# A change to a kernel

A Trainium2 kernel in Tile. Each change is traced through the code before it is run; then its result is given, and at the end why.

## The inputs

From the reference program:

~~~python
kernel_name = 'mk_prb_d2_jaxref_r8_40acb0'
~~~

The reference program's inputs, by name, type and shape:

~~~text
L0_attn_x: float32 [4, 512, 128]
L0_attn_W_disp: float32 [128, 256]
L0_attn_W_val: float32 [128, 128]
L0_attn_rel_pos_emb: float32 [64, 16]
L0_attn_W_strain: float32 [16, 16]
L0_attn_W_pos: float32 [16, 16]
L0_attn_W_bond: float32 [16, 1]
L0_attn_W_dmg: float32 [16, 16]
L0_attn_b_dmg: float32 [16]
L0_attn_W_dmg_out: float32 [16, 1]
L0_attn_b_dmg_out: float32 [1]
L0_attn_W_cproj: float32 [128, 128]
L0_ffn_scale: float32 [128]
L0_ffn_gate_w: float32 [16, 128]
L0_ffn_gate_b: float32 [16]
L0_ffn_mlp1_w: float32 [16, 256, 128]
L0_ffn_mlp1_b: float32 [16, 256]
L0_ffn_mlp2_w: float32 [16, 128, 128]
L0_ffn_mlp2_b: float32 [16, 128]
L1_attn_w_qkv: float32 [128, 384]
L1_attn_w_out: float32 [128, 128]
L1_ffn_rw1: float32 [128, 512]
L1_ffn_rb1: float32 [512]
L1_ffn_rw2: float32 [512, 8]
L1_ffn_rb2: float32 [8]
L1_ffn_W1: float32 [8, 128, 512]
L1_ffn_b1: float32 [8, 512]
L1_ffn_W2: float32 [8, 512, 128]
L1_ffn_b2: float32 [8, 128]
~~~

## The kernel

This version passes the check below. Parts that the changes do not touch are left out, as marked.

~~~python
import math
from contextlib import ExitStack
import concourse.bass as bass
import concourse.tile as tile
# ... lines 5 to 10 stand in the diff
PSUM = bass.MemoryType.PSUM
P = 128
B, T, C = 4, 512, 128
NT = B * T // P
TPB = T // P
H = 16
BD = 16
WIN = 64
PADW = T + 4
BW = 192
# ... lines 21 to 32 stand in the diff
    for name, n in CONST_COLS.items():
        offs[name] = (at, at + n)
        at += n
    return offs, at
def shape_constants():
    import numpy as np
    p = np.arange(P)
    m = np.arange(P)
    d8 = 4 * (p // 64) + p % 4
    parts = {
        "ident": np.eye(P),
        "hmask": p[:, None] // BD == np.arange(8)[None, :],
        "mask8": np.where(np.arange(8)[None, :] < d8[:, None], MASKED, 0.0),
        "lt16": np.broadcast_to(np.tril(np.ones((E0, E0)), -1)[None], (P, E0, E0)),
# ... lines 47 to 52 stand in the diff
    )
def woven(*tracks):
    live = [[g, n, 0] for g, n in tracks]
    while live:
        t = min(live, key=lambda v: (v[2] + 1) / v[1])
        t[2] += 1
        if next(t[0], "end") == "end" or t[2] == t[1]:
            live.remove(t)
        yield
def weave(*tracks):
    for _ in woven(*tracks):
        pass
@with_exitstack
def two_layers(ctx: ExitStack, tc: tile.TileContext, w: dict, consts: bass.AP, out: bass.AP):
    nc = tc.nc
    keep = ctx.enter_context(tc.tile_pool(name="keep", bufs=1))
    small = ctx.enter_context(tc.tile_pool(name="small", bufs=2))
    ps_acc = ctx.enter_context(tc.tile_pool(name="ps_acc", bufs=1, space=PSUM))
    ps_f = ctx.enter_context(tc.tile_pool(name="ps_f", bufs=2, space=PSUM))
    dram = ctx.enter_context(tc.tile_pool(name="dram", bufs=1, space=bass.MemoryType.DRAM))
    def bank():
        return ps_f.tile([P, 512], FP, tag="f", name="bank")
    def accbank():
        return ps_acc.tile([P, 512], FP, tag="acc", name="accbank")
    x1 = keep.tile([P, NT, C], FP, name="x1")
    x_in = w["L0_attn_x"].rearrange("b (t p) c -> p b t c", p=P)
    def load_row(b):
        nc.sync.dma_start(out=x1[:, b * TPB:(b + 1) * TPB, :], in_=x_in[:, b])
    load_row(0)
    offs, ncols = const_offsets()
    cst = keep.tile([P, ncols], FP, name="cst")
    nc.scalar.dma_start(out=cst, in_=consts)
    def c_(name):
        return cst[:, offs[name][0]:offs[name][1]]
    ident = c_("ident")
    w_disp = keep.tile([C, H * BD], FP, name="w_disp")
    nc.scalar.dma_start(out=w_disp, in_=w["L0_attn_W_disp"])
    bonds = keep.tile([BD, 35], FP, name="bonds")
    nc.sync.dma_start(out=bonds[:, 0:16], in_=w["L0_attn_W_strain"])
    nc.sync.dma_start(out=bonds[:, 16:32], in_=w["L0_attn_W_dmg"])
    nc.sync.dma_start(out=bonds[:, 32:33], in_=w["L0_attn_W_bond"])
    nc.sync.dma_start(out=bonds[:, 33:34], in_=w["L0_attn_W_dmg_out"])
    nc.sync.dma_start(out=bonds[:, 34:35], in_=w["L0_attn_b_dmg"][:, None])
    b_out = keep.tile([P, 1], FP, name="b_out")
    nc.sync.dma_start(out=b_out, in_=w["L0_attn_b_dmg_out"].partition_broadcast(P))
    w_pos = keep.tile([BD, BD], FP, name="w_pos")
# ... lines 99 to 108 stand in the diff
    nc.sync.dma_start(out=b1_0, in_=w["L0_ffn_mlp1_b"])
    gate_b = keep.tile([P, E0], FP, name="gate_b")
    nc.sync.dma_start(out=gate_b, in_=w["L0_ffn_gate_b"].partition_broadcast(P))
    w_val = keep.tile([C, C], FP, name="w_val")
    nc.sync.dma_start(out=w_val, in_=w["L0_attn_W_val"])
    b2_0 = keep.tile([E0, C], FP, name="b2_0")
    nc.sync.dma_start(out=b2_0, in_=w["L0_ffn_mlp2_b"])
    for b in range(1, B):
        load_row(b)
    w_cproj = keep.tile([C, C], FP, name="w_cproj")
    nc.sync.dma_start(out=w_cproj, in_=w["L0_attn_W_cproj"])
    rw2 = keep.tile([P, 4, E1], FP, name="rw2")
# ... lines 121 to 128 stand in the diff
    nc.vector.memset(top, 0.5 * ALPHA * LIMIT)
    pst = bank()
    nc.tensor.matmul(pst[:, 0:35], c_("rep")[:BD, :], bonds, start=True, stop=True)
    brep = keep.tile([P, 35], FP, name="brep")
    nc.scalar.copy(brep, pst[:, 0:35])
    hmask = c_("hmask")
    blocks = keep.tile([P, 2, P], FP, name="blocks")
    place = keep.tile([P, 2, 35], FP, name="place")
    nc.vector.memset(place, 0.0)
    for kind in range(2):
        nc.vector.tensor_tensor(
            blocks[:, kind, :].rearrange("p (h d) -> p h d", h=8),
            brep[:, None, kind * 16:(kind + 1) * 16].to_broadcast([P, 8, 16]),
            hmask[:, :, None].to_broadcast([P, 8, 16]),
            ALU.mult,
        )
        nc.vector.tensor_scalar_mul(place[:, kind, 3:35:4], hmask, brep[:, 32 + kind:33 + kind])
    b_dmg = brep[:, 34:35]
    w_posrep = keep.tile([BD, 8, BD], FP, name="w_posrep")
    nc.vector.tensor_copy(w_posrep, w_pos[:, None, :].to_broadcast([BD, 8, BD]))
    pst = bank()
    nc.tensor.transpose(pst[:BD, 0:WIN], rel, ident[:WIN, :WIN])
    relT = keep.tile([BD, WIN], FP, name="relT")
    nc.scalar.copy(relT, pst[:BD, 0:WIN])
    pst = bank()
    nc.tensor.matmul(pst[:, 0:WIN], w_posrep.rearrange("k h d -> k (h d)"), relT, start=True, stop=True)
    posb = keep.tile([P, WIN], FP, name="posb")
    nc.scalar.copy(posb, pst[:, 0:WIN])
    def layernorm(b, dst, pin=False):
        mv = small.tile([P, TPB, 2], FP, tag="mv", name="mv")
        for i in range(TPB):
            st = small.tile([P, 6], FP, tag="st", name="st")
            ins = nc.vector.bn_stats(st, x1[:, b * TPB + i, :])
# ... lines 162 to 165 left out
        for i in range(TPB):
            nc.vector.tensor_scalar(
                dst[:, i, :], x1[:, b * TPB + i, :], mv[:, i, 0:1], rs[:, i:i + 1],
                ALU.subtract, ALU.mult,
            )
    def inv_sqrt(src, scale):
        sd = small.tile([P, TPB], FP, tag="sd", name="sd")
        nc.scalar.activation(sd, src, AF.Sqrt, bias=eps, scale=scale)
        rs = small.tile([P, TPB], FP, tag="rs", name="rs")
        nc.vector.reciprocal(rs, sd)
        return rs
    def transposed(src):
        pt = bank()
# ... lines 179 to 185 stand in the diff
        other = g[:, :, None, :].to_broadcast(shape)
        own = g[:, :, :, None].to_broadcast(shape)
        gt4 = gt.rearrange("p t (a b) -> p t a b", a=n)
        eq4 = eq.rearrange("p t (a b) -> p t a b", a=n)
        nc.vector.tensor_tensor(gt4, other, own, ALU.is_gt)
        nc.vector.tensor_tensor(eq4, other, own, ALU.is_equal)
        nc.vector.tensor_tensor(eq, eq, less[:, None, :].to_broadcast([P, TPB, n * n]), ALU.mult)
# ... lines 193 to 199 stand in the diff
        nc.scalar.activation(dst, dst, AF.Exp)
        nc.vector.tensor_tensor(dst, dst, rank, ALU.mult)
        nc.vector.tensor_reduce(mx, dst, AX.X, ALU.add)
        nc.vector.reciprocal(mx, mx)
        nc.vector.tensor_tensor(dst, dst, mx[:, :, None].to_broadcast([P, TPB, n]), ALU.mult)
    def route_rows(pool, route, n, store, scale):
        pt = bank()
        for i in range(TPB):
            nc.tensor.transpose(pt[:n, i * P:(i + 1) * P], route[:, i, :], ident)
        rT = pool.tile([n, T], FP, tag=f"rT{n}", name="rT", bufs=1)
        nc.scalar.copy(rT, pt[:n, :])
        rs = rT
        if scale != 1.0:
            rs = pool.tile([n, T], FP, tag=f"rs{n}", name="rs", bufs=1)
            nc.scalar.mul(rs, pt[:n, :], scale)
        nc.sync.dma_start(out=store, in_=rs)
        return rT
    def rows_of(b):
        return x1[:, b * TPB:(b + 1) * TPB, :].rearrange("p t c -> p (t c)")
    def add_rows(b, py):
        nc.vector.tensor_tensor(rows_of(b), rows_of(b), py, ALU.add)
    chain = ctx.enter_context(tc.tile_pool(name="chain", bufs=2))
    wp = ctx.enter_context(tc.tile_pool(name="wp", bufs=2))
    xT = keep.tile([C, B * T], FP, name="xT")
    ROW = 8 * T
# ... lines 225 to 231 stand in the diff
        nc.gpsimd.memset(va[i][:, :, 8:9], 1.0)
    def band_values(b, valn):
        o = chain.tile([P, TPB, C], FP, tag="o", name="o", bufs=1)
        for st in range(TPB):
            f = wp.tile([P, 8, P], FP, tag="f", name="f")
            for dq in range(2):
                for dd in range(4):
                    at = by_t.offset + (dq * 64 + dd) * ROW + st * P + 4 * dq + dd
                    nc.sync.dma_start(
                        out=f[dq * 64 + dd:(dq + 1) * 64:4],
                        in_=bass.AP(by_t.tensor, at, [[4 * ROW, H], [T + 8, 8], [1, P]]),
                    )
            yield
            g = wp.tile([P, H, WIN], FP, tag="g", name="g", bufs=1)
            for half in range(2):
                pt = bank()
                for i in range(4):
                    nc.tensor.transpose(pt[:, i * P:(i + 1) * P], f[:, 4 * half + i, :], ident)
                nc.scalar.copy(
                    g[:, :, 32 * half:32 * half + 32].rearrange("p h (q d) -> p q h d", d=4),
                    pt.rearrange("p (q h d) -> p q h d", h=H, d=4),
                )
            rows = by_s[st * P:(st + 1) * P, :]
            nc.sync.dma_start(out=rows.rearrange("s (h c) -> s h c", h=H)[:, :, 0:WIN], in_=g)
            v = va[st % 2]
            nc.scalar.copy(v[:, :, 0:8], valn[:, st, :].rearrange("p (h e) -> p h e", e=8))
            yield
            wbs = []
            for half in range(2):
                wb = wp.tile([P, 8, BW], FP, tag="w", name="wb")
                wbs.append(wb)
                for own in (True, False)[:1 + (st > 0)]:
                    s = st if own else st - 1
                    n = P if own else BW - P
                    at = by_s.offset + s * P * H * BW + half * 8 * BW + (0 if own else P)
# ... lines 267 to 272 left out
            for half in range(2):
                wb = wbs[half]
                for g4 in range(2 * half, 2 * half + 2):
                    for own in (True, False)[:1 + (st > 0)]:
                        for hh in range(4):
                            h = g4 * 4 + hh
                            at = acc[hh * 32:hh * 32 + 32, g4 * P:(g4 + 1) * P]
                            if own:
                                nc.tensor.matmul(
                                    at, va[st % 2][:, h, :], wb[:, h % 8, 0:P], start=True, stop=(st == 0)
                                )
                            else:
                                nc.tensor.matmul(
                                    at[:, 0:BW - P], va[(st - 1) % 2][:, h, :], wb[:, h % 8, P:BW],
                                    start=False, stop=True,
                                )
            avs = chain.tile([P, 4, P], FP, tag="avs", name="avs", bufs=1)
            nc.scalar.copy(avs.rearrange("p g t -> p (g t)"), acc)
            yield
            pt = transposed(avs)
            pt3 = pt.rearrange("p (h e) -> p h e", h=H)
            rd = small.tile([P, H, 1], FP, tag="rd0", name="rd")
            nc.vector.reciprocal(rd, pt3[:, :, 8:9])
            nc.vector.tensor_tensor(
                o[:, st, :].rearrange("p (h e) -> p h e", h=H), pt3[:, :, 0:8],
                rd.to_broadcast([P, H, 8]), ALU.mult,
            )
            yield
        pt = transposed(o)
        oT = chain.tile([C, T], FP, tag="avs", name="oT", bufs=1)
        nc.scalar.copy(oT, pt)
        yield
        py = bank()
        for t in range(TPB):
            nc.tensor.matmul(py[:, t * P:(t + 1) * P], oT[:, t * P:(t + 1) * P], w_cproj, start=True, stop=True)
# ... lines 308 to 337 stand in the diff
        for i in range(TPB):
            for c in range(4):
                nc.tensor.matmul(
                    pg[:, i * E1:(i + 1) * E1], hs[c][:, i * P:(i + 1) * P], rw2[:, c, :],
                    start=(c == 0), stop=(c == 3),
                )
        scores = small.tile([P, TPB, E1], FP, tag="scores1", name="scores1")
        nc.vector.tensor_tensor(
# ... lines 346 to 388 stand in the diff
    with ExitStack() as l0:
        prep = l0.enter_context(tc.tile_pool(name="prep", bufs=1))
        hold = l0.enter_context(tc.tile_pool(name="hold0", bufs=2))
        zp = l0.enter_context(tc.tile_pool(name="zp", bufs=4))
        lp = l0.enter_context(tc.tile_pool(name="lp", bufs=1))
        ap_ = l0.enter_context(tc.tile_pool(name="ap", bufs=2))
        fp = l0.enter_context(tc.tile_pool(name="fp", bufs=2))
        ps_l = l0.enter_context(tc.tile_pool(name="ps_l", bufs=2, space=PSUM))
        ps_g = l0.enter_context(tc.tile_pool(name="ps_g", bufs=3, space=PSUM))
# ... lines 398 to 406 left out
        merged = lp.tile([C, 2, 2, P], FP, name="merged")
        for hg in range(2):
            pt = bank()
            nc.tensor.transpose(pt[:, 0:P], w_disp[:, hg * P:(hg + 1) * P], ident)
            wdT = prep.tile([P, P], FP, tag="wdT", name="wdT")
            nc.scalar.copy(wdT, pt[:, 0:P])
            pm = bank()
            for kind in range(2):
                nc.tensor.matmul(pm[:, kind * P:(kind + 1) * P], wdT, blocks[:, kind, :], start=True, stop=True)
            nc.scalar.copy(merged[:, :, hg, :], pm[:, 0:2 * P].rearrange("p (k n) -> p k n", k=2))
        ready = {}
        def prepare(b):
            xn = prep.tile([P, TPB, C], FP, tag="xn", name="xn")
            layernorm(b, xn, b > 0)
            pt = transposed(xn)
# ... lines 422 to 440 left out
            xb = x1[:, b * TPB:(b + 1) * TPB, :]
            nc.vector.tensor_tensor(xb, xb, xn, ALU.add)
            yield
            pt = transposed(sq)
# ... lines 445 to 454 left out
            scores = small.tile([P, TPB, E0], FP, tag="scores0", name="scores0")
# ... lines 456 to 460 left out
            route = small.tile([P, TPB, E0], FP, tag="route0", name="route0")
            routes(zp, "z", scores, E0, K0, c_("lt16"), route)
            rT = route_rows(hold, route, E0, route_d[0][b], LIMIT + 1.0)
            ready[b] += [valn, tT, rT]
            yield
        def band_logits(b):
            proj = ready[b][0]
            mx = ap_.tile([P, T], FP, tag="mx", name="mx", bufs=1)
            for do in range(8):
                lo = 8 * do
                dmg = ap_.tile([P, T], FP, tag="dmg", name="dmg", bufs=1)
                for kind in (1, 0):
                    ps = ps_l.tile([P, T], FP, tag="l", name="lbank")
                    for dd in range(4):
# ... lines 475 to 480 left out
                        own = bass.AP(u.tensor, u.offset, [u.ap[0], [0, 2], [PADW, 2], [1, n]])
# ... lines 482 to 490 left out
                        with tc.high_priority(offset=4000):
                            for dq in range(2):
                                for hg in range(2):
                                    q = dq * 64 + hg * 32
                                    mm = nc.tensor.matmul(
# ... lines 496 to 517 left out
            pt = transposed(mx.rearrange("p (t c) -> p t c", t=TPB))
# ... lines 519 to 529 left out
            pt = transposed(me.rearrange("p s q h d -> p s (q h d)"))
# ... lines 531 to 542 left out
        def expert_weights(e, b):
# ... lines 544 to 547 left out
            w1 = fp.tile([P, 2, C], FP, tag="w1", name="w1", bufs=1)
            nc.sync.dma_start(out=w1, in_=w["L0_ffn_mlp1_w"][e].rearrange("(i two) h -> i two h", two=2))
            w2 = fp.tile([P, P], FP, tag="w2", name="w2", bufs=1)
# ... lines 551 to 559 left out
        def gated_experts(b):
            _, _, tT, rT = ready[b]
# ... lines 562 to 566 left out
            late = []
# ... lines 568 to 577 left out
            for e in range(E0):
                wT = ahead
                r8 = fp.tile([P, T], FP, tag="r8", name="r8")
                nc.sync.dma_start(out=r8, in_=route_d[0][b][e].partition_broadcast(P))
# ... lines 582 to 584 left out
                nc.scalar.activation(glu, pg, AF.Relu, bias=b_glu[:, e:e + 1], scale=-1.0)
                th = fp.tile([P, T], FP, tag="th", name="th")
                nc.scalar.activation(th, glu, AF.Tanh, bias=top, scale=-0.5 * ALPHA)
# ... lines 588 to 590 left out
                nc.scalar.activation(lin, pl, AF.Relu, bias=b_lin[:, e:e + 1])
                if e + 1 < E0:
                    ahead = expert_weights(e + 1, b)
                if late:
                    finish(*late)
                late = (e, wT, r8, glu, th, lin)
                yield
            finish(*late)
            add_rows(b, ya)
        preparation = prepare(0)
        for _ in range(2):
            next(preparation)
# ... lines 603 to 612 stand in the diff
        nc.tensor.transpose(pst[:, 16:32], b1_0v[:, 0, :], ident[:E0, :E0])
        nc.tensor.transpose(pst[:, 32:48], b1_0v[:, 1, :], ident[:E0, :E0])
        gbt = keep.tile([P, 3, E0], FP, name="gbt")
        nc.scalar.copy(gbt.rearrange("p a e -> p (a e)"), pst[:, 0:48])
        gate_wT, b_glu = gbt[:, 0, :], gbt[:, 1, :]
# ... lines 618 to 624 stand in the diff
                weave((logits_b, 6), (preparation, 4))
            first = [(logits_b, 30 if b else 24), (gated_b, 7)]
# ... lines 627 to 636 stand in the diff
            weave(*second)
    ctx1 = ctx.enter_context(ExitStack())
    work = ctx1.enter_context(tc.tile_pool(name="work", bufs=2))
    one = ctx1.enter_context(tc.tile_pool(name="one", bufs=1))
    ep = ctx1.enter_context(tc.tile_pool(name="ep", bufs=2))
    ps_q = ctx1.enter_context(tc.tile_pool(name="ps_q", bufs=1, space=PSUM))
    ps_a = ctx1.enter_context(tc.tile_pool(name="ps_a", bufs=1, space=PSUM))
    def abank():
        return ps_a.tile([P, T], FP, tag="a", name="abank")
    w_qkv = one.tile([C, 3 * C], FP, name="w_qkv")
    nc.sync.dma_start(out=w_qkv, in_=w["L1_attn_w_qkv"])
    w_out = one.tile([C, C], FP, name="w_out")
    nc.sync.dma_start(out=w_out, in_=w["L1_attn_w_out"])
    wqk = one.tile([C, 2, 4, 4, 32], FP, name="wqk")
    nc.gpsimd.memset(wqk, 0.0)
    for s in range(2):
        nc.vector.tensor_copy(
            wqk[:, s, :, :, 0:8].rearrange("c g h e -> c (g h) e"),
            w_qkv[:, s * C:(s + 1) * C].rearrange("c (h e) -> c h e", e=8),
# ... lines 656 to 658 left out
    for i in range(2):
        nc.gpsimd.memset(qpad[i], 0.0)
        nc.gpsimd.tensor_copy(
            kpad[i].rearrange("p g t -> p (g t)"), c_("ones8").to_broadcast([P, 4 * T])
# ... lines 663 to 671 left out
    AHEAD = 12
    def full_attention():
# ... lines 674 to 678 left out
        def in_order(mm):
            if last:
                tc.add_manual_dep(
                    mm.ins, last[-1].ins.name,
# ... lines 683 to 685 left out
            last.append(mm)
        def columns(src):
            pt = abank()
            for i in range(TPB):
                nc.tensor.transpose(pt[:, i * P:(i + 1) * P], src[:, i, :], ident)
            return pt
        def values(b):
            pv = abank()
            for i in range(TPB):
                nc.tensor.matmul(
                    pv[:, i * P:(i + 1) * P], xT[:, b * T + i * P:b * T + (i + 1) * P],
                    w_qkv[:, 2 * C:3 * C], start=True, stop=True,
                )
            nc.vector.tensor_copy(
                vaug[b % 2][:, :, :, 0:8], pv.rearrange("p (t h e) -> p t h e", t=TPB, e=8)
            )
            outs[b] = work.tile([P, TPB, C], FP, tag="o1", name="o1")
        def rows_apart(b, s):
            pd = abank()
# ... lines 705 to 711 stand in the diff
            for h in range(4):
                nc.sync.dma_start(
                    out=to[32 * h:32 * h + 8], in_=qk_d[s].rearrange("(g h e) t -> h e g t", g=4, e=8)[h]
                )
            for g in range(4):
                (q, k)[s][4 * b + g] = to[:, g, :]
        def queries(n):
            b, g = groups[n]
            pq = abank()
            nc.tensor.matmul(
                pq, wqk[:, 0, g].rearrange("c h e -> c (h e)"), xT[:, b * T:(b + 1) * T], start=True, stop=True
            )
            q[n] = work.tile([P, T], FP, tag="q", name="q")
            nc.scalar.copy(q[n], pq)
        def keys(n):
            b, g = groups[n]
            pk = abank()
            nc.tensor.matmul(
                pk, wqk[:, 1, g].rearrange("c h e -> c (h e)"), xT[:, b * T:(b + 1) * T], start=True, stop=True
            )
            k[n] = work.tile([P, T], FP, tag="k", name="k", bufs=3)
            nc.scalar.activation(k[n], pk, AF.Identity, bias=c_("ones8"))
        def with_maxima(n):
            pt = columns(nmax[n % 2].rearrange("p t h e -> p t (h e)"))
            qa[n] = work.tile([P, T], FP, tag="qa", name="qa")
            nc.vector.tensor_tensor(qa[n], pt, q[n], ALU.add)
        def weigh(n, i):
# ... lines 739 to 741 left out
            for h in range(4):
                r = 32 * h
                with tc.high_priority(offset=FIRST):
                    mm = nc.tensor.matmul(
# ... lines 746 to 748 left out
                in_order(mm)
            if i == TPB - 1:
                avs = work.tile([P, TPB, P], FP, tag="avs1", name="avs1")
                nc.scalar.copy(avs.rearrange("p t n -> p (t n)"), av[n])
                av[n] = avs
        def normalise(n):
            b, g = groups[n]
            pt = columns(av[n])
            rd = small.tile([P, TPB * 4, 1], FP, tag="rd", name="rd")
            nc.vector.reciprocal(rd, pt.rearrange("p (t h e) -> p (t h) e", t=TPB, h=4)[:, :, 8:9])
            nc.vector.tensor_tensor(
                outs[b][:, :, g * 32:(g + 1) * 32].rearrange("p t (h e) -> p t h e", h=4),
                pt.rearrange("p (t h e) -> p t h e", t=TPB, h=4)[:, :, :, 0:8],
                rd.rearrange("p (t h) x -> p t h x", t=TPB).to_broadcast([P, TPB, 4, 8]),
                ALU.mult,
            )
        def turned(b):
            oT = work.tile([C, T], FP, tag="oT1", name="oT1")
            nc.scalar.copy(oT, columns(outs[b]))
            outs[b] = oT
        def project_out(b):
            py = abank()
            for i in range(TPB):
                nc.tensor.matmul(
# ... lines 773 to 779 stand in the diff
            todo.setdefault(t, []).append((f, args))
        pairs = [(n, i, two) for n in range(len(groups)) for i in range(TPB) for two in (0, 2)]
        steps, head = [], AHEAD // 2
        for j in range(head):
            steps.append((pairs[2 * j:2 * j + 2], []))
        m_step = {j: j // 2 for j in range(AHEAD)}
        x_step = {}
        for j in range(AHEAD, len(pairs)):
            x_step[j - AHEAD] = m_step[j] = len(steps)
            n, i, two = pairs[j - AHEAD]
            steps.append(([pairs[j]], [(n, i, 2 - pairs[j][2])]))
        for j in range(len(pairs) - AHEAD, len(pairs), 2):
            x_step[j] = x_step[j + 1] = len(steps)
            steps.append(([], pairs[j:j + 2]))
        for n, (b, g) in enumerate(groups):
            t = m_step[8 * n]
            if b == 0:
                at(t - 5 if n > 1 else t - 3, queries, n)
                at(t - 3 if n > 1 else t - 2, keys, n)
            elif g == 0:
                at(t - 13, rows_apart, b, 0)
                at(t - 11, rows_apart, b, 1)
            if g == 0:
                at(t + 1, values, b)
            at(m_step[8 * n + 7] + 1, with_maxima, n)
# ... lines 805 to 811 left out
        for t in range(min(todo), max(todo) + 1):
            ms, xs = steps[t] if 0 <= t < len(steps) else ([], [])
# ... lines 814 to 816 left out
            for kind, (n, i, two) in [("m", p) for p in ms] + [("x", p) for p in xs]:
                ps = ps_q.tile([P, 2, T], FP, tag=next(tags), name="score")
                for h in range(two, two + 2):
                    r = slice(32 * h, 32 * h + 32)
                    own, seen = (q[n], k[n]) if kind == "m" else (k[n], qa[n])
                    with tc.high_priority(offset=FIRST):
                        mm = nc.tensor.matmul(
                            ps[:, h - two, :], own[r, i * P:(i + 1) * P], seen[r, :], start=True, stop=True
                        )
                    new = not work_on and h == two
                    in_order(mm)
                    if new:
                        for f in before:
                            tc.add_manual_dep(
                                mm.ins, f.ins.name,
# ... lines 832 to 834 left out
                work_on.append((kind, n, i, two, ps))
            for kind, n, i, two, ps in work_on[::-1]:
                if kind == "m":
                    with tc.high_priority(offset=FIRST):
                        freed.append(nc.vector.tensor_reduce(
                            nmax[n % 2][:, i, two:two + 2, 8:9], ps, AX.X, ALU.max, negate=True
                        ))
                else:
                    if (n, i) not in ex:
                        ex[n, i] = ep.tile([P, 4, T], FP, tag="ex", name="ex")
                    with tc.high_priority(offset=FIRST):
                        freed.append(nc.scalar.activation(ex[n, i][:, two:two + 2, :], ps, AF.Exp, scale=inv))
            for f, args in todo.get(t, []):
                f(*args)
            if t % 2:
# ... lines 850 to 867 stand in the diff
    import concourse.bacc as _bacc
    import concourse.tile as _tile
    from concourse import mybir as _mybir
    from concourse.bass_utils import run_bass_kernel_spmd as _run
    nc = _bacc.Bacc("TRN2", target_bir_lowering=False, num_devices=1)
    arrays, args = {}, {}
    for name in _INS:
# ... lines 875 to 880 stand in the diff
    ).ap()
    out = nc.dram_tensor("out_0", (B, T, C), FP, kind="ExternalOutput").ap()
    with _tile.TileContext(nc) as tc:
        two_layers(tc, args, consts, out)
    r = _run(nc, [arrays], core_ids=[0])
    return r.results[0]["out_0"]
~~~

## The check

Each version is built for the chip and then run in the instruction-level simulator with its race detector on. The run must end, and the outputs must be finite and agree with the reference within bounds. A version can fail by a data race, a semaphore race, a deadlock, NaN or inf, wrong values, a read of memory that it has not written, or a refusal by the build. The simulator fills memory that was never written with NaN and refuses most reads of bytes that still belong to an earlier tile. Tile gives a tile its slot at its first write; tiles of one tag take their slots in the order in which the code first writes them, while other ready work may be reordered; a deadlock over slots is found when the kernel is built. The race detector takes semaphore waits and drains, with what follows from them, as order. Queue order serves between TensorE's matmuls and transposes, except in the row-tile case below; on another engine it does not order a compute instruction's write after an earlier compute instruction's read, whatever the distance. It also counts as data races, when nothing orders them, two engines on one PSUM bank and 32-partition quadrant, reads included; two matmuls from different row tiles of one tiling mode into one bank and quadrant; and two Pool instructions in which different Q7 cores both read or both write the same 16 partitions, the cores being counted from each operand's start partition. A wait on an engine's compute instruction covers its earlier compute instructions. Most reads of SBUF or PSUM bytes last written under another tensor's name are refused, padding included.

## Change 1, to the kernel above

~~~diff
--- before.py
+++ after.py
@@ -5,6 +5,7 @@
 from concourse import mybir
 from concourse._compat import with_exitstack
 FP = mybir.dt.float32
+I32 = mybir.dt.int32
 AF = mybir.ActivationFunctionType
 ALU = mybir.AluOpType
 AX = mybir.AxisListType
@@ -21,12 +22,16 @@
 E0, K0 = 16, 4
 E1, K1 = 8, 2
 F1 = 512
+NS = 2 * TPB
+NB = (NS * P * K1 + E1 * (P - 1)) // P
+WX = 2 * F1 + 4 + C
 LIMIT = 7.0
 ALPHA = 1.702
 EPS = 1e-5
 MASKED = -1.0e30
 CONST_COLS = {
     "ident": 128, "hmask": 8, "mask8": 8, "lt16": 256, "lt8": 64, "ones8": 1, "rep": 128,
+    "upper": 128, "full": NB, "count": NB, "own": 1, "token": NS, "along": 128,
 }
 def const_offsets():
     at, offs = 0, {}
@@ -47,6 +52,12 @@
         "lt8": np.broadcast_to(np.tril(np.ones((E1, E1)), -1)[None], (P, E1, E1)),
         "ones8": p[:, None] % 32 == 8,
         "rep": (p[:, None] == m[None, :] % BD),
+        "upper": p[:, None] < m[None, :],
+        "full": np.broadcast_to(P * np.arange(NB)[None], (P, NB)),
+        "count": np.broadcast_to(np.arange(NB)[None], (P, NB)),
+        "own": p[:, None],
+        "token": p[:, None] + P * np.arange(NS)[None, :],
+        "along": np.broadcast_to(m[None, :], (P, P)),
     }
     return np.concatenate(
         [np.asarray(parts[k], np.float32).reshape(P, -1) for k in CONST_COLS], axis=1
@@ -99,10 +110,9 @@
     nc.sync.dma_start(out=w_pos, in_=w["L0_attn_W_pos"])
     rel = keep.tile([WIN, BD], FP, name="rel")
     nc.sync.dma_start(out=rel, in_=w["L0_attn_rel_pos_emb"])
-    rows = keep.tile([37, 128], FP, name="rows")
-    nc.sync.dma_start(out=rows[0:32, :], in_=w["L1_ffn_b1"].rearrange("e (c f) -> (e c) f", f=128))
-    nc.sync.dma_start(out=rows[32:36, :], in_=w["L1_ffn_rb1"].rearrange("(c f) -> c f", f=128))
-    nc.sync.dma_start(out=rows[36:37, :], in_=w["L0_ffn_scale"][None, :])
+    rows = keep.tile([5, 128], FP, name="rows")
+    nc.sync.dma_start(out=rows[0:4, :], in_=w["L1_ffn_rb1"].rearrange("(c f) -> c f", f=128))
+    nc.sync.dma_start(out=rows[4:5, :], in_=w["L0_ffn_scale"][None, :])
     gate_w = keep.tile([E0, C], FP, name="gate_w")
     nc.sync.dma_start(out=gate_w, in_=w["L0_ffn_gate_w"])
     b1_0 = keep.tile([E0, 256], FP, name="b1_0")
@@ -121,8 +131,6 @@
     nc.sync.dma_start(out=rw2, in_=w["L1_ffn_rw2"].rearrange("(c p) e -> p c e", p=P))
     rb2 = keep.tile([P, E1], FP, name="rb2")
     nc.sync.dma_start(out=rb2, in_=w["L1_ffn_rb2"].partition_broadcast(P))
-    b2_1 = keep.tile([E1, C], FP, name="b2_1")
-    nc.sync.dma_start(out=b2_1, in_=w["L1_ffn_b2"])
     eps = keep.tile([P, 1], FP, name="eps")
     nc.vector.memset(eps, EPS)
     top = keep.tile([P, 1], FP, name="top")
@@ -179,7 +187,7 @@
         for i in range(TPB):
             nc.tensor.transpose(pt[:, i * P:(i + 1) * P], src[:, i, :], ident)
         return pt
-    def routes(pool, tag, g, n, k, less, dst):
+    def routes(pool, tag, g, n, k, less, dst, picks=None):
         shape = [P, TPB, n, n]
         both = pool.tile([P, 2, TPB, n * n], FP, tag=tag, name="both")
         gt, eq = both[:, 0], both[:, 1]
@@ -193,7 +201,8 @@
         nc.vector.tensor_tensor(gt, gt, eq, ALU.add)
         rank = small.tile([P, TPB, n], FP, tag=f"rank{n}", name="rank")
         nc.vector.tensor_reduce(rank, gt4, AX.X, ALU.add)
-        nc.vector.tensor_scalar(rank, rank, float(k), None, ALU.is_lt)
+        rank, ranks = rank if picks is None else picks, rank
+        nc.vector.tensor_scalar(rank, ranks, float(k), None, ALU.is_lt)
         mx = small.tile([P, TPB], FP, tag="rmx", name="rmx")
         nc.vector.tensor_reduce(mx, g, AX.X, ALU.max)
         nc.vector.tensor_tensor(dst, g, mx[:, :, None].to_broadcast([P, TPB, n]), ALU.subtract)
@@ -225,7 +234,7 @@
     by_t = dram.tile([P + 1, ROW], FP, name="by_t")
     by_s = dram.tile([T, H * BW], FP, name="by_s")
     wT_all = dram.tile([E0, P, 3 * P], FP, name="wT_all")
-    route_d = [[dram.tile([n, T], FP, name=f"route{n}_{b}") for b in range(B)] for n in (E0, E1)]
+    route_d = [[dram.tile([n, T], FP, name=f"route{n}_{b}") for b in range(B)] for n in (E0,)]
     va = [keep.tile([P, H, 32], FP, name=f"va{i}") for i in range(2)]
     for i in range(2):
         nc.gpsimd.memset(va[i], 0.0)
@@ -308,30 +317,45 @@
         add_rows(b, py)
         yield
     pace = []
-    def hidden(wt, bias, b, c):
-        ph = bank()
-        mm = nc.tensor.matmul(ph, wt[:, c * P:(c + 1) * P], xT[:, b * T:(b + 1) * T], start=True, stop=True)
+    def paced(mm):
         if pace:
             tc.add_manual_dep(
                 mm.ins, pace[-1].ins.name,
                 mybir.DependencyInfo(mybir.DependencyClass.NoSync, mybir.DependencyReason.DATA),
                 reason="experts spread over the steps",
             )
-        h = chain.tile([P, T], FP, tag="h", name="h", bufs=5)
-        nc.scalar.activation(h, ph, AF.Relu, bias=bias[:, c:c + 1])
-        return h
-    def relu_experts(b):
+    class Pairs:
+        pass
+    sets, part_of = {}, {}
+    ones = keep.tile([P, P], FP, name="ones")
+    nc.gpsimd.memset(ones, 1.0)
+    xs_d = [dram.tile([NS * P, C], FP, name=f"xs{s}") for s in range(2)]
+    ys_d = [dram.tile([NB * P, C], FP, name=f"ys{s}") for s in range(2)]
+    def begin(b, pool, deep):
+        if b not in part_of:
+            made = sets[b // 2] = Pairs()
+            made.gates = chain.tile([P, NS, E1], FP, tag="gates", name="gates")
+            made.picks = chain.tile([P, NS, E1], FP, tag="picks", name="picks")
+            part_of[b] = part_of[b + 1] = made
+        own = slice(b % 2 * TPB, (b % 2 + 1) * TPB)
         xn = chain.tile([P, TPB, C], FP, tag="o", name="xn", bufs=1)
-        rw1 = chain.tile([C, F1], FP, tag="ew1", name="rw1")
+        rw1 = pool.tile([P, WX], FP, tag="wx", name="rw1", bufs=deep)[:, 0:F1]
         nc.sync.dma_start(out=rw1, in_=w["L1_ffn_rw1"])
         layernorm(b, xn)
+        nc.sync.dma_start(
+            out=xs_d[b // 2][b % 2 * T:(b % 2 + 1) * T, :].rearrange("(t p) c -> p t c", p=P), in_=xn
+        )
         yield
         pt = transposed(xn)
         nc.scalar.copy(xT[:, b * T:(b + 1) * T], pt)
         yield
         hs = []
         for c in range(4):
-            hs.append(hidden(rw1, cols[:, 32:36], b, c))
+            ph = bank()
+            paced(nc.tensor.matmul(ph, rw1[:, c * P:(c + 1) * P], xT[:, b * T:(b + 1) * T], start=True, stop=True))
+            h = chain.tile([P, T], FP, tag="h", name="h", bufs=4)
+            nc.scalar.activation(h, ph, AF.Relu, bias=cols[:, c:c + 1])
+            hs.append(h)
             if c % 2:
                 yield
         pg = bank()
@@ -346,43 +370,187 @@
             scores, pg[:, :TPB * E1].rearrange("p (t e) -> p t e", e=E1),
             rb2[:, None, :].to_broadcast([P, TPB, E1]), ALU.add,
         )
-        route = small.tile([P, TPB, E1], FP, tag="route1", name="route1")
-        routes(small, "pairs", scores, E1, K1, c_("lt8"), route)
-        yield
-        rT = route_rows(small, route, E1, route_d[1][b], 1.0)
-        py = bank()
-        nc.tensor.matmul(py, b2_1, rT, start=True, stop=True)
-        total = chain.tile([C, T], FP, tag="total", name="total", bufs=1)
-        nc.scalar.copy(total, py)
-        yield
-        old = None
-        for e in range(E1 + 1):
-            if e < E1:
-                w1 = chain.tile([C, F1], FP, tag="ew1", name="ew1")
-                nc.sync.dma_start(out=w1, in_=w["L1_ffn_W1"][e])
-                w2 = chain.tile([P, 4, C], FP, tag="ew2", name="ew2")
-                nc.sync.dma_start(out=w2, in_=w["L1_ffn_W2"][e].rearrange("(c p) d -> p c d", p=P))
-                r = chain.tile([P, T], FP, tag="r", name="r")
-                nc.sync.dma_start(out=r, in_=route_d[1][b][e].partition_broadcast(P))
-            new = []
-            if old:
-                py = bank()
+        routes(
+            small, "pairs", scores, E1, K1, c_("lt8"), part_of[b].gates[:, own, :], part_of[b].picks[:, own, :]
+        )
+        yield
+    def pairs(s, pool, deep):
+        m = sets[s]
+        shape = [P, NS, E1]
+        picks, gates = m.picks, m.gates
+        pt = bank()
+        flat = picks.rearrange("p t e -> p (t e)")
+        nc.tensor.matmul(pt[:, 0:NS * E1], c_("upper"), flat, start=True, stop=True)
+        nc.tensor.matmul(pt[:, NS * E1:2 * NS * E1], ones, flat, start=True, stop=True)
+        inside = pt[:, 0:NS * E1].rearrange("p (t e) -> p t e", e=E1)
+        pre = pool.tile([P, NS + 1, E1], FP, tag="pre", name="pre")
+        nc.vector.memset(pre[:, 0, :], 0.0)
+        for i in range(NS):
+            nc.vector.tensor_tensor(
+                pre[:, i + 1, :], pre[:, i, :], pt[:, (NS + i) * E1:(NS + i + 1) * E1], ALU.add
+            )
+        n = pre[:, NS, :]
+        t64 = pool.tile([P, E1, NS], FP, tag="t64", name="t64")
+        nc.vector.tensor_tensor(
+            t64, n[:, :, None].to_broadcast([P, E1, NS]), c_("full")[:, None, 0:NS].to_broadcast([P, E1, NS]), ALU.is_gt
+        )
+        blk = pool.tile([P, 3, E1], FP, tag="blk", name="blk")
+        nc.vector.tensor_reduce(blk[:, 0, :], t64, AX.X, ALU.add)
+        t8 = pool.tile([P, E1, E1], FP, tag="t8", name="t8")
+        nc.vector.tensor_tensor(
+            t8, c_("lt8").rearrange("p (a b) -> p a b", a=E1), blk[:, 0:1, :].to_broadcast([P, E1, E1]), ALU.mult
+        )
+        nc.vector.tensor_reduce(blk[:, 1, :], t8, AX.X, ALU.add)
+        nc.vector.tensor_tensor(blk[:, 2, :], blk[:, 1, :], blk[:, 0, :], ALU.add)
+        off = pool.tile(shape, FP, tag="off", name="off")
+        nc.vector.scalar_tensor_tensor(
+            off, blk[:, 1:2, :].to_broadcast(shape), float(P), pre[:, 0:NS, :], ALU.mult, ALU.add
+        )
+        nc.vector.scalar_tensor_tensor(off, inside, 1.0, off, ALU.add, ALU.add)
+        yield
+        far = float(2 * NB * P)
+        two = pool.tile([P, 2, NS, E1], FP, tag="two", name="two")
+        nc.vector.tensor_tensor(two[:, 0], off, picks, ALU.mult)
+        nc.vector.scalar_tensor_tensor(two[:, 1], off, far, picks, ALU.subtract, ALU.mult)
+        ends = pool.tile([P, 2, NS], FP, tag="ends", name="ends")
+        nc.vector.tensor_reduce(ends[:, 0, :], two[:, 0], AX.X, ALU.max)
+        nc.vector.tensor_reduce(ends[:, 1, :], two[:, 1], AX.X, ALU.min)
+        at = pool.tile([P, 2, NS], FP, tag="at", name="at")
+        place_ = pool.tile([P, 2, NS], I32, tag="place", name="place_")
+        for k in range(2):
+            nc.vector.tensor_scalar(
+                at[:, k, :], ends[:, k, :], (-1.0, far - 1.0)[k], float(NB * P - 1), ALU.add, ALU.min
+            )
+        nc.vector.tensor_copy(place_, at)
+        yield
+        at = at.rearrange("p k t -> p (k t)")
+        n2 = 2 * NS
+        wide = [P, n2, NB]
+        tb = chain.tile([P, T], FP, tag="h", name="tb", bufs=4)[:, 0:n2 * NB].rearrange("p (n j) -> p n j", j=NB)
+        in_blk = pool.tile([P, 2, n2], FP, tag="in_blk", name="in_blk")
+        count = c_("count")[:, None, :].to_broadcast(wide)
+        nc.vector.tensor_tensor(
+            tb, at[:, :, None].to_broadcast(wide), c_("full")[:, None, :].to_broadcast(wide), ALU.is_ge
+        )
+        nc.vector.tensor_reduce(in_blk[:, 0, :], tb, AX.X, ALU.add)
+        nc.vector.tensor_scalar(in_blk[:, 0, :], in_blk[:, 0, :], 1.0, None, ALU.subtract)
+        nc.vector.scalar_tensor_tensor(in_blk[:, 1, :], in_blk[:, 0, :], -float(P), at, ALU.mult, ALU.add)
+        nc.vector.tensor_tensor(tb, in_blk[:, 0, :, None].to_broadcast(wide), count, ALU.is_equal)
+        nc.vector.tensor_tensor(
+            tb.rearrange("p (k t) j -> p k t j", k=2), tb.rearrange("p (k t) j -> p k t j", k=2),
+            c_("token")[:, None, :, None].to_broadcast([P, 2, NS, NB]), ALU.mult,
+        )
+        pt = bank()
+        for t in range(n2):
+            if not t % 4:
+                sel = pool.tile([P, 4, P], FP, tag="sel", name="sel", bufs=2)
+                nc.vector.tensor_tensor(
+                    sel, in_blk[:, 1, t:t + 4, None].to_broadcast([P, 4, P]),
+                    c_("along")[:, None, :].to_broadcast([P, 4, P]), ALU.is_equal,
+                )
+            nc.tensor.matmul(pt[:, 0:NB], sel[:, t % 4, :], tb[:, t, :], start=(t == 0), stop=(t == n2 - 1))
+        whose = pool.tile([P, NB], I32, tag="whose", name="whose")
+        nc.vector.tensor_copy(whose, pt[:, 0:NB])
+        xs, ys = xs_d[s], ys_d[s]
+        yield
+        tj = chain.tile([P, T], FP, tag="h", name="tj", bufs=4)[:, 0:NB * E1].rearrange("p (j e) -> p j e", e=E1)
+        nc.vector.tensor_tensor(
+            tj, blk[:, 2:3, :].to_broadcast([P, NB, E1]), c_("count")[:, :, None].to_broadcast([P, NB, E1]), ALU.is_le
+        )
+        be = pool.tile([P, NB], FP, tag="be", name="be")
+        nc.vector.tensor_reduce(be, tj, AX.X, ALU.add)
+        nc.vector.tensor_scalar(be, be, float(P), float(P * (E1 - 1)), ALU.mult, ALU.min)
+        which = pool.tile([P, NB], I32, tag="which", name="which")
+        nc.vector.tensor_scalar(which, be, c_("own"), None, ALU.add)
+        nc.vector.tensor_tensor(two, two, ends[:, :, :, None].to_broadcast([P, 2, NS, E1]), ALU.is_equal)
+        nc.vector.tensor_tensor(two, two, gates[:, None].to_broadcast([P, 2, NS, E1]), ALU.mult)
+        gate = pool.tile([P, 2, NS], FP, tag="gate", name="gate")
+        nc.vector.tensor_reduce(gate, two, AX.X, ALU.add)
+        yield
+        wx, xb, xbT = {}, {}, {}
+        def fetch(to, rows, index):
+            nc.gpsimd.indirect_dma_start(
+                out=to, out_offset=None, in_=rows, in_offset=bass.IndirectOffsetOnAxis(ap=index, axis=0)
+            )
+        def weights(j):
+            wx[j] = pool.tile([P, WX], FP, tag="wx", name="wx", bufs=deep)
+            fetch(wx[j], w["pair_weights"], which[:, j:j + 1])
+        def load(g):
+            k = min(2, NB - 2 * g)
+            xb[g] = pool.tile([P, 2, C], FP, tag="xb", name="xb", bufs=2)
+            for i in range(k):
+                fetch(xb[g][:, i, :], xs[:, :], whose[:, 2 * g + i:2 * g + i + 1])
+        def turn(g):
+            k = min(2, NB - 2 * g)
+            pt = bank()
+            for i in range(k):
+                nc.tensor.transpose(pt[:, i * P:(i + 1) * P], xb[g][:, i, :], ident)
+            xbT[g] = pool.tile([C, 2 * P], FP, tag="xbT", name="xbT", bufs=2)
+            nc.scalar.copy(xbT[g][:, 0:k * P], pt[:, 0:k * P])
+        def second(j, h):
+            py = bank()
             for c in range(4):
-                if e < E1:
-                    new.append(hidden(w1, cols[:, e * 4:e * 4 + 4], b, c))
-                if pace:
-                    yield
-                if old:
-                    nc.tensor.matmul(py, old[1][:, c, :], old[0][c], start=(c == 0), stop=(c == 3))
-                yield
-            if old:
-                part = chain.tile([C, T], FP, tag="part", name="part", bufs=1)
-                nc.vector.tensor_tensor(part, py, old[2], ALU.mult)
-                nc.gpsimd.tensor_tensor(total, total, part, ALU.add)
-            old = (new, w2, r)
-        pt = transposed(total.rearrange("p (t c) -> p t c", t=TPB))
-        add_rows(b, pt)
-        yield
+                nc.tensor.matmul(
+                    py[:, 0:C], h[:, c * P:(c + 1) * P], wx[j][:, F1 + c * P:F1 + (c + 1) * P],
+                    start=(c == 0), stop=(c == 3),
+                )
+            y = pool.tile([P, C], FP, tag="y", name="y")
+            nc.vector.tensor_tensor(y, py[:, 0:C], wx[j][:, 2 * F1 + 4:WX], ALU.add)
+            nc.sync.dma_start(out=ys[j * P:(j + 1) * P, :], in_=y)
+        for j in range(deep):
+            weights(j)
+        load(0)
+        yield
+        load(1)
+        turn(0)
+        yield
+        late = None
+        for j in range(NB):
+            g = j // 2
+            if j + deep < NB:
+                weights(j + deep)
+            if j % 2 and 2 * (g + 1) < NB:
+                turn(g + 1)
+                if 2 * (g + 2) < NB:
+                    load(g + 2)
+            ph = bank()
+            for c in range(4):
+                mm = nc.tensor.matmul(
+                    ph[:, c * P:(c + 1) * P], wx[j][:, c * P:(c + 1) * P],
+                    xbT[g][:, j % 2 * P:(j % 2 + 1) * P], start=True, stop=True,
+                )
+                if not c:
+                    paced(mm)
+            h = chain.tile([P, T], FP, tag="h", name="h", bufs=4)
+            for c in range(4):
+                b1 = wx[j][:, 2 * F1 + c:2 * F1 + c + 1]
+                to = h[:, c * P:(c + 1) * P]
+                if c % 2:
+                    nc.vector.tensor_scalar(to, ph[:, c * P:(c + 1) * P], b1, 0.0, ALU.add, ALU.max)
+                else:
+                    nc.scalar.activation(to, ph[:, c * P:(c + 1) * P], AF.Relu, bias=b1)
+            yield
+            if late:
+                second(*late)
+            late = (j, h)
+            yield
+        second(*late)
+        yield
+        got = {}
+        for g in range(NS // 2 + 1):
+            if g < NS // 2:
+                got[g] = pool.tile([P, 2, 2, C], FP, tag="sel", name="got", bufs=2)
+                for i in range(2):
+                    for k in range(2):
+                        fetch(got[g][:, i, k, :], ys[:, :], place_[:, k, 2 * g + i:2 * g + i + 1])
+            if g:
+                for t in range(2 * g - 2, 2 * g):
+                    x = x1[:, s * NS + t, :]
+                    for k in range(2):
+                        nc.vector.scalar_tensor_tensor(
+                            x, got[g - 1][:, t % 2, k, :], gate[:, k, t:t + 1], x, ALU.mult, ALU.add
+                        )
+            yield
     def after(*parts):
         for p in parts:
             yield from p
@@ -603,10 +771,10 @@
         half_b_out = keep.tile([P, 1], FP, name="half_b_out")
         nc.vector.tensor_scalar_mul(half_b_out, b_out, 0.5)
         pst = bank()
-        nc.tensor.transpose(pst[:, 0:37], rows, ident[:37, :37])
-        cols = keep.tile([P, 37], FP, name="cols")
-        nc.scalar.copy(cols, pst[:, 0:37])
-        scale0 = cols[:, 36:37]
+        nc.tensor.transpose(pst[:, 0:5], rows, ident[:5, :5])
+        cols = keep.tile([P, 5], FP, name="cols")
+        nc.scalar.copy(cols, pst[:, 0:5])
+        scale0 = cols[:, 4:5]
         pst = bank()
         nc.tensor.transpose(pst[:, 0:16], gate_w, ident[:E0, :E0])
         b1_0v = b1_0.rearrange("e (i two) -> e two i", two=2)
@@ -618,7 +786,8 @@
         nc.vector.tensor_scalar(gbt[:, 1, :], gbt[:, 1, :], -1.0, LIMIT, ALU.mult, ALU.add)
         b_lin = keep.tile([P, E0], FP, name="b_lin")
         nc.vector.tensor_scalar_add(b_lin, gbt[:, 2, :], -LIMIT)
-        experts = {}
+        pq = l0.enter_context(tc.tile_pool(name="pairs0", bufs=1))
+        both = after(begin(1, pq, 2), pairs(0, pq, 2))
         for b in range(B):
             logits_b, gated_b = band_logits(b), gated_experts(b)
             if not b:
@@ -627,10 +796,13 @@
             second = [(logits_b, 37), (gated_b, 10)]
             if b:
                 first.append((band_values(b - 1, ready[b - 1][1]), 23))
-                experts[b - 1] = relu_experts(b - 1)
-                second.append((experts[b - 1], 22 if b == B - 1 else 12))
-            if b > 1:
-                first.append((experts[b - 2], 33))
+            if b == 1:
+                second.append((begin(0, pq, 2), 6))
+            if b == 2:
+                second.append((both, 19))
+            if b == 3:
+                first.append((both, 24))
+                second.append((after(both, begin(2, pq, 2)), 27))
             if b + 1 < B:
                 second.append((prepare(b + 1), 6))
             weave(*first)
@@ -705,7 +877,7 @@
             nc.tensor.matmul(
                 pd, w_qkv[:, s * C:(s + 1) * C], xT[:, b * T:(b + 1) * T], start=True, stop=True
             )
-            dense = work.tile([P, T], FP, tag="dense", name="dense")
+            dense = work.tile([P, T], FP, tag="dense", name="dense", bufs=1)
             nc.scalar.copy(dense, pd)
             nc.sync.dma_start(out=qk_d[s], in_=dense)
             to = (qpad, kpad)[s][b % 2]
@@ -773,7 +945,7 @@
                     py[:, i * P:(i + 1) * P], outs[b][:, i * P:(i + 1) * P], w_out, start=True, stop=True
                 )
             add_rows(b, py)
-            if b < B - 1:
+            if b < 2:
                 nc.sync.dma_start(out=x_out[:, b], in_=x1[:, b * TPB:(b + 1) * TPB, :])
         todo = {}
         def at(t, f, *args):
@@ -850,18 +1022,19 @@
                 for _ in range(1 + (t % 8 in (1, 7))):
                     yield
     x_out = out.rearrange("b (t p) c -> p b t c", p=P)
+    pq = ctx1.enter_context(tc.tile_pool(name="pairs1", bufs=1))
     weave(
         (full_attention(), 106),
-        (after(woven((band_values(B - 1, ready[B - 1][1]), 23), (experts[B - 2], 42)), relu_experts(B - 1)), 22 + 42 + 79 + 4),
+        (after(band_values(B - 1, ready[B - 1][1]), begin(B - 1, pq, 3), pairs(1, pq, 3)), 22 + 5 + 58 + 2),
     )
-    nc.sync.dma_start(out=x_out[:, B - 1], in_=x1[:, (B - 1) * TPB:B * TPB, :])
+    for b in range(2, B):
+        nc.sync.dma_start(out=x_out[:, b], in_=x1[:, b * TPB:(b + 1) * TPB, :])
 _INS = [
     "L0_attn_x", "L0_attn_W_disp", "L0_attn_W_val", "L0_attn_rel_pos_emb", "L0_attn_W_strain",
     "L0_attn_W_pos", "L0_attn_W_bond", "L0_attn_W_dmg", "L0_attn_b_dmg", "L0_attn_W_dmg_out",
     "L0_attn_b_dmg_out", "L0_attn_W_cproj", "L0_ffn_scale", "L0_ffn_gate_w", "L0_ffn_gate_b",
     "L0_ffn_mlp1_w", "L0_ffn_mlp1_b", "L0_ffn_mlp2_w", "L0_ffn_mlp2_b", "L1_attn_w_qkv",
-    "L1_attn_w_out", "L1_ffn_rw1", "L1_ffn_rb1", "L1_ffn_rw2", "L1_ffn_rb2", "L1_ffn_W1",
-    "L1_ffn_b1", "L1_ffn_W2", "L1_ffn_b2",
+    "L1_attn_w_out", "L1_ffn_rw1", "L1_ffn_rb1", "L1_ffn_rw2", "L1_ffn_rb2",
 ]
 def kernel(**inputs):
     import numpy as _np
@@ -875,6 +1048,14 @@
         a = _np.ascontiguousarray(inputs[name])
         arrays[f"in_{name}"] = a
         args[name] = nc.dram_tensor(f"in_{name}", a.shape, _mybir.dt.from_np(a.dtype), kind="ExternalInput").ap()
+    part = [_np.asarray(inputs[f"L1_ffn_{n}"]) for n in ("W1", "W2", "b1", "b2")]
+    arrays["pair_weights"] = _np.ascontiguousarray(_np.concatenate([
+        part[0],
+        part[1].reshape(E1, 4, P, C).transpose(0, 2, 1, 3).reshape(E1, P, F1),
+        part[2].reshape(E1, 4, P).transpose(0, 2, 1),
+        _np.broadcast_to(part[3][:, None, :], (E1, P, C)),
+    ], axis=2).reshape(E1 * P, WX))
+    args["pair_weights"] = nc.dram_tensor("pair_weights", (E1 * P, WX), FP, kind="ExternalInput").ap()
     arrays["shape_constants"] = shape_constants()
     consts = nc.dram_tensor(
         "shape_constants", arrays["shape_constants"].shape, FP, kind="ExternalInput"
~~~

### Trace

1. Hunks in order.
- Constants: `NS`, `NB`, `WX`, `I32`, six new constant groups.
- `rows` shrinks from 37 to 5 partitions, and `cols` with it. `b2_1` goes.
- `routes` gains `picks`. `route_d` loses its second list.
- `relu_experts` becomes `begin` and `pairs`. Tag `h` goes from 5 slots to 4. New tags are `gates`, `picks`, `wx`, `xb`, `xbT`, `sel`, `y` and small ones. New DRAM tiles are `xs_d` and `ys_d`.
- Weave lists change, `dense` gets one slot, `x_out` stores move, and the host packs `pair_weights`.

2. Numbers. `NS` = 8. `NB` = (8·128·2 + 8·127)//128 = 3064//128 = 23. `WX` = 1024+4+128 = 1156. Can eight experts with 2048 pairs need more than 23 blocks? Each ceiling adds at most 127 rows, so 3064/128 bounds it and 23 holds. `tb` takes 16·23 = 368 of 512 columns and `tj` takes 184.

3. `rows`: 0:4 is `rb1`, row 4 is the scale. The transpose uses `ident[:5, :5]`, `scale0 = cols[:, 4:5]`, and `begin` reads `cols[:, c:c + 1]`. The indices agree.

4. `routes`: `rank, ranks = rank if picks is None else picks, rank` parses as a pair. The comparison writes `picks`, and `dst` is multiplied by it. Two calls fill columns 0:4 and 4:8 of `gates` and `picks` before `pairs` reads all eight.

5. Positions. `upper[p,m]` = p<m as stationary gives the count of earlier partitions; `ones` gives tile totals. Both matmuls have `start=True` in one bank. The second clears written bits over the bank, but the Trainium skill's PSUM page says only bits are cleared, not data, and nothing accumulates afterwards. `pre` is an exclusive prefix with `n` in slot 8. `t64` tests n > 0, 128, …, 896; n=1024 gives 8 blocks, n=0 gives 0. `lt8` sums earlier experts. `off` = 128·base + prefix + inside + 1, at most 2944.

6. Two picks per token. `two[:,0]` holds off or 0, and max finds the later one. `two[:,1]` holds off−5888 or 0, and min finds the earlier one. `at` subtracts 1 or adds 5887, so both are zero-based and capped at 2943. The gate uses `is_equal` against `ends`: an unpicked 0 never equals a maximum ≥1 or a negative minimum. The integers are exact in fp32.

7. `whose`: block = count(at ≥ 128j) − 1, remainder = at − 128·block. `sel` is one-hot in the remainder, `tb` carries the token in its block column, and sixteen matmuls accumulate with start at t=0 and stop at t=15 in one bank. Destinations are unique, so no sum mixes tokens; empty rows give token 0, a valid row. Four `sel` tiles rotate in two slots, each released by its four matmuls.

8. `which`: the count of ends ≤ j, times 128, is capped at 896; adding `own` gives at most 1023 of 1024 rows. In the host pack, W2 at (e,p,c,d) matches `wx[j][:, F1 + c * P:...]`, b1 sits at column 1024+c, and b2 at 1028:1156. The second product gives [token, d], so adding b2 along columns is right.

9. Main loop. `load(0)`, `load(1)`, `turn(0)` come first. j=1: `turn(1)`, `load(2)`. j=11: `turn(6)`, `load(7)`. j=19: `load(11)`. j=21: `turn(11)`. Group 11 has k=1; only half of `xb` is written, and j=22 reads that half. All 23 `ys` blocks are stored before the first `got`.

10. Could `weights(j + deep)` hang? It is traced ahead of the uses of `wx[j]`, whose slot it needs. Those uses depend on `xbT`, `h` and banks, never on `wx[j+deep]`. The slot is taken at the first write, while `ph` and `second` are ready work that may go first. The tag order wx 0..22 holds. `load(g + 2)` waits only on `turn(g)`. No cycle results.

11. Does the split ReLU collide? ScalarE and VectorE read different columns of one `ph` bank, and reads against reads do count. Both are accesses to one tile, and Tile serializes any same-bank pair of engines within a tensor. That closes it.

12. Tag `h` with 4 slots: `begin` holds exactly four, freed by the `pg` matmuls. `tb`, `tj` and then two live `h` tiles follow in sequence. The other `begin` and `pairs` calls are chained by `after` and `begin(0)` runs in an earlier weave, so two holders never overlap. The tag `o` sharer `band_values(b-1)` has finished in `first`.

13. Weave counts. `begin` yields 5. `pairs` yields 4+2+46+1+5 = 58. `both` is 63: 19 at b=2, 24 at b=3, 20 left; with `begin(2)` 25, and the end falls within 27. Last: the old count makes `band_values` 22; 22+5+58 = 85, plus the end, within 87. `xT` for row 3 is written near 24/87 of the weave, earlier than the old place and well before attention reaches row 3.

14. Output. Pair 0's gather is done before layer 1, so storing rows 0 and 1 after `add_rows` is complete. Rows 2 and 3 are stored after the weave. Both additions to `x1` commute and pass through tracked accesses.

15. DRAM order. Gathers name all of `xs[:, :]` and `ys[:, :]` as source, so they follow every store to those tiles. `got` has two slots; got[2] reuses got[0], read at trip 1. All four slices are written before reading.

16. Space. `pairs1` holds wx 13,872, xb 2048, xbT 2048, sel 4096, y 512 and about 2.3 KiB of small tiles, near 25 KB. Against it go about 21 KB of old expert tiles and 2048 of `dense`. Layer 1's growth is a few KiB; the exact total cannot be formed because the shapes of some tiles are left out. At a guess, the printed sizes with likely shapes stay near 205 KB of about 208 KiB. Layer 0 grows by about 2 KB.

17. Forecast. The routing arithmetic, block bounds and slot order hold. The riskiest new access is the `ys` gather; `fetch(got[g][:, i, k, :], ys[:, :], ...)` after 23 full stores closes it. Remaining risk lies in the SBUF total and the indirect-load builder rules. A pass is expected.

Verdict before the run: it passes the check (chance of passing: 80 in 100).

### Result

The version passed the check. It also gave the right result on a Trainium2 chip.

## Why change 1 passed

A near version read memory that it had not written, or went out of bounds:

~~~text
RuntimeError: Attempt to read data for sbuf tensor picks_6260 (id: 1031) accessed memory that's partially uninitialized
~~~

From that version to this one:

~~~diff
--- before.py
+++ after.py
@@ -800,8 +800,8 @@
                 second.append((begin(0, pq, 2), 6))
             if b == 2:
-                second.append((both, 18))
+                second.append((both, 19))
             if b == 3:
                 first.append((both, 24))
-                second.append((after(both, begin(2, pq, 2)), 22))
+                second.append((after(both, begin(2, pq, 2)), 27))
             if b + 1 < B:
                 second.append((prepare(b + 1), 6))
@@ -1026,5 +1026,5 @@
     weave(
         (full_attention(), 106),
-        (after(band_values(B - 1, ready[B - 1][1]), begin(B - 1, pq, 3), pairs(1, pq, 3)), 23 + 6 + 54 + 4),
+        (after(band_values(B - 1, ready[B - 1][1]), begin(B - 1, pq, 3), pairs(1, pq, 3)), 22 + 5 + 58 + 2),
     )
     for b in range(2, B):
~~~

`woven` drops a track once `t[2] == t[1]`, ended or not, so budgets that together, over all the weaves that take a generator up and with any direct `next` calls added, fall below its segment count leave code untraced. That rule comes from the code.

`begin` has 5 yields and `pairs` has 4 + 2 + 46 + 1 + 5 = 58, so `both` needs 63 calls. The passing budgets run 19 + 24 = 43. The 20 left plus 5 for `begin(2)` make 25, and `second.append((after(both, begin(2, pq, 2)), 27))` covers them.

The near version ran 18 + 24 = 42, leaving 21 + 5 = 26 against a budget of 22. Twenty-one calls finish `both` and one reaches the first yield of `begin(2)`. Its `routes(` call is never traced, so columns 0:4 of the second pair's `picks` have no writer. `begin(3)` writes only 4:8, and `pairs(1)` then reads all eight through `flat`. This fits the message, which names `picks_6260` as "partially uninitialized"; that the reader is the first count matmul is likely, since the message does not say.

In the last weave, 23 + 6 + 54 + 4 and 22 + 5 + 58 + 2 are both 87, so that edit changes no budget.

The trace in hindsight. The forecast was right. Step 13 decided it: 58 segments in `pairs`, 63 in `both`, 20 left, 25 needed within 27; all recount correctly. Step 4 named the reader's need, both halves of `picks` written before `pairs` reads eight columns.

Step 17 calls the `ys` gather "the riskiest new access"; the near run shows the segment budgets were a sharper edge, already closed in step 13.

Step 13's 22 for `band_values` rests partly on left-out lines. Step 16's "near 205 KB" is a guess over unprinted shapes; the pass settles that the space suffices and that the builder accepts the indirect loads. The chip run gave the right result too.

To carry over. Where generators are interleaved under fixed step budgets that cut a track off, count the yields left at every hand-over and compare them with the budget. Then check that the last segment still holds each write a later reader needs.
